# A change to a kernel

A Trainium2 kernel in Tile. Each change is traced through the code before it is run; then its result is given, and at the end why.

## The inputs

From the reference program:

~~~python
kernel_name = 'mk_conv_preact_d4_conv_nchw192_6d5073'
~~~

The reference program's inputs, by name, type and shape:

~~~text
x: float32 [2, 192, 96, 96]
L0_conv_w_reduce: float32 [180, 192]
L0_conv_b_reduce: float32 [180]
L0_conv_w_offset: float32 [360, 180]
L0_conv_b_offset: float32 [360]
L0_conv_w_dcnw: float32 [180, 180, 3, 3]
L0_conv_b_dcnw: float32 [180]
L0_conv_w_dcnh: float32 [180, 180, 3, 3]
L0_conv_b_dcnh: float32 [180]
L0_conv_w_expand: float32 [192, 180]
L0_conv_b_expand: float32 [192]
L0_conv_w_attn: float32 [2, 180]
L0_conv_b_attn: float32 [2]
L1_conv_merge_w: float32 [192, 192, 1, 1]
L1_conv_merge_b: float32 [192]
L2_conv_Wk: float32 [192, 192]
L2_conv_Wv: float32 [192, 192]
L2_conv_Wr: float32 [192, 192]
L2_conv_Wo: float32 [192, 192]
L2_conv_ln_g: float32 [192]
L2_conv_ln_b: float32 [192]
L2_conv_w_decay: float32 [192]
L2_conv_u: float32 [192]
L3_conv_W_in: float32 [768, 192]
L3_conv_conv_w: float32 [384, 1, 4]
L3_conv_conv_b: float32 [384]
L3_conv_W_x: float32 [44, 384]
L3_conv_W_dt: float32 [384, 12]
L3_conv_b_dt: float32 [384]
L3_conv_A_log: float32 [384, 16]
L3_conv_D: float32 [384]
L3_conv_W_out: float32 [192, 384]
~~~

## The kernel

This version passes the check below. Parts that the changes do not touch are left out, as marked.

~~~python
from contextlib import ExitStack
import concourse.bass as bass
from concourse import mybir
from concourse.masks import make_identity
F32 = mybir.dt.float32
I32 = mybir.dt.int32
AF = mybir.ActivationFunctionType
ALU = mybir.AluOpType
AX = mybir.AxisListType
PSUM = bass.MemoryType.PSUM
DRAM = bass.MemoryType.DRAM
B, C, H, W = 2, 192, 96, 96
HW = H * W
P = 128
CH = 96
CM, MH = 180, 90
G, CG, KK = 10, 18, 9
NS = 2 * G * KK
PITCH = 106
FRAME = 4
CW = 194
QW = 98
REACH = 2
PS = 4
WS = PS + 2 * REACH
WN = WS * WS
MIDDLE = (WS - 1) / 2
LT = P
TILES = ((8, 16), (4, 32), (32, 4))
STRIPS = 12
NT = STRIPS * 6 + 3 + 4
# ... lines 32 to 37 stand in the diff
N512 = HW // 512
KCH = -(-G * KK * CG // P)
EPS = 1e-5
DI, NST, DTR = 384, 16, 12
ND = DI // P
def rows_of(ap, n):
    return bass.AP(ap.tensor, ap.offset, [[0, n], [1, ap.size()]])
def halves(ap):
    return ap.rearrange("(k p) t -> p k t", k=2)
class Net:
    def __init__(self, tc, ctx, ins):
        self.tc, self.nc, self.ins = tc, tc.nc, ins
        nc = self.nc
        self.const = ctx.enter_context(tc.tile_pool(name="const", bufs=1))
        self.dram = ctx.enter_context(tc.tile_pool(name="dram", bufs=1, space=DRAM))
# ... lines 53 to 57 left out
    def load(self, name, shape, src=None, pool=None):
        t = (pool or self.const).tile(shape, F32, name=f"sb_{name}")
        self.nc.sync.dma_start(out=t, in_=self.ins[name] if src is None else src)
# ... lines 61 to 65 left out
    def gn(self, layer, b, stats):
# ... lines 67 to 69 left out
        with tc.tile_pool(name=f"gn{layer}{b}", bufs=1) as sm, tc.tile_pool(
# ... lines 71 to 95 left out
    def stats_of(self, src, b, stats):
        nc, tc = self.nc, self.tc
        with tc.tile_pool(name=f"st{b}", bufs=4 - 2 * b) as sb:
            for n in range(0, N512, 3):
                xt = sb.tile([CH, 2, 3 * 512], F32, name="xt")
# ... lines 101 to 107 left out
    def layer0(self, x, out):
        nc, tc, ins = self.nc, self.tc, self.ins
        new = [self.new_stats(1, b) for b in range(B)]
        with ExitStack() as ctx:
            wp = ctx.enter_context(tc.tile_pool(name="w0", bufs=1))
            xp_d, o_d, f_d, u_d, top = [], [], [], [], []
            for b in range(B):
                xp_d.append(self.dram.tile([PITCH, PITCH, CW], F32, name=f"xp_d{b}"))
                o_d.append(self.dram.tile([OB + HW + OA, 2 * NS], F32, name=f"o_d{b}"))
                f_d.append(self.dram.tile([2, CM, HW], F32, name=f"f_d{b}"))
                u_d.append(self.dram.tile([NT * LT, 2 * NS], F32, name=f"u_d{b}"))
                top.append(wp.tile([P, 8], F32, name=f"top{b}"))
# ... lines 120 to 122 left out
            with tc.tile_pool(name="wn0", bufs=1) as wn:
                first = self.new_stats(0, 0)
# ... lines 125 to 128 left out
                with tc.tile_pool(name="r0", bufs=4) as sb, tc.tile_pool(
                    name="r0p", bufs=6, space=PSUM
                ) as ps:
                    con = self.near_constants(wn, at_d)
# ... lines 133 to 144 left out
                with tc.tile_pool(name="r1", bufs=2) as sb:
# ... lines 146 to 165 left out
    def reduce_constants(self, wn, xp_d, o_d):
# ... lines 167 to 169 left out
        with tc.tile_pool(name="wr0", bufs=1) as wr, tc.tile_pool(
            name="wrp0", bufs=2, space=PSUM
        ) as ps:
# ... lines 173 to 222 left out
            for b in range(B):
                for lo, hi in ((0, F), (F + H, PITCH)):
                    rows = xp_d[b][lo:hi].rearrange("y x c -> (y x c)")
# ... lines 226 to 245 left out
    def reduce0(self, x, gn, wall, bias, xp_d, o_d, sb, ps, name, queue):
        nc = self.nc
        cut = (CM + 2 * NS) // 2
        def load(p0):
            xt = sb.tile([CH, 2, P], F32, name="xt")
            nc.sync.dma_start(out=xt, in_=halves(x)[:, :, p0 : p0 + P])
            return xt
        xt = load(0)
        for p0 in range(0, HW, P):
# ... lines 255 to 257 left out
            if p0 + P < HW:
                xt = load(p0 + P)
# ... lines 260 to 300 left out
        at = (first + (a - 1) * W - 1) * 2 * NS + 3 * a * c
# ... lines 302 to 306 left out
    def near_constants(self, wn, at_d):
        nc, tc, ins = self.nc, self.tc, self.ins
        con = {}
        base = wn.tile([P, len(TILES), 2, NS], F32, name="base")
        with tc.tile_pool(name="pl0", bufs=1) as tmp:
            lane = tmp.tile([P, 1], F32, name="lane")
# ... lines 313 to 322 left out
            def count(out, v, step, n):
# ... lines 324 to 328 left out
            at = tmp.tile([P, len(TILES), 4], F32, name="at")
            inner = tmp.tile([P, 2], F32, name="inner")
            whole = tmp.tile([P, 1], F32, name="whole")
            for kind, (rows, columns) in enumerate(TILES):
# ... lines 333 to 337 left out
                for a, (v, n) in enumerate(((row, rows), (column, columns))):
                    first = at[:, kind, 2 * a + 1 : 2 * a + 2]
# ... lines 340 to 366 left out
            for kind, (t0, n) in enumerate(((0, nt), (nt, 3), (nt + 3, 4))):
                for a in range(2):
                    nc.vector.tensor_tensor(
                        where[:, t0 : t0 + n, 2 * a : 2 * a + 2],
                        at[:, kind, 2 * a : 2 * a + 2].unsqueeze(1).to_broadcast([P, n, 2]),
                        corner[:, a, t0 : t0 + n].unsqueeze(2).to_broadcast([P, n, 2]),
# ... lines 373 to 375 left out
        con["base"] = base
        step = wn.tile([P, WS], F32, name="step")
        for w in range(WS):
            nc.vector.memset(step[:, w : w + 1], float(w))
        con["step"] = step
        num = wn.tile([P, NS], F32, name="num")
        ramp(num, [[1, NS]], 1)
        con["num"] = num
        numt = wn.tile([P, NT], F32, name="numt")
        ramp(numt, [[256, NT]], 0)
        con["numt"] = numt
        ones = wn.tile([P, 1], F32, name="ones")
        nc.vector.memset(ones, 1.0)
        con["ones"] = ones
        mid = wn.tile([P, 1], F32, name="mid")
        nc.vector.memset(mid, -MIDDLE)
        con["mid"] = mid
        one = wn.tile([1, P], F32, name="one")
# ... lines 394 to 410 stand in the diff
        for cv in range(2):
            for c in range(0, CM, CO):
                for half in range(2):
                    lo, hi = max(c, half * MH), min(c + CO, half * MH + MH)
                    if lo < hi:
                        nc.gpsimd.dma_start(
                            out=bo[cv * CO + lo - c : cv * CO + hi - c, c // CO : c // CO + 1],
                            in_=ins["b_dcn"][lo - half * MH : hi - half * MH, cv, half : half + 1],
                        )
        con["bo"] = bo
        return con
    def near0(self, b, xp_d, o_d, u_d, f_d, sums, far, top, con, aside=None):
        nc, tc = self.nc, self.tc
        with ExitStack() as ctx:
            sb = ctx.enter_context(tc.tile_pool(name=f"n0{b}", bufs=2))
# ... lines 426 to 432 stand in the diff
            tot = s1.tile([P, NO, STRIPS + 1], F32, name="tot")
            lst = s1.tile([P, NT, 8], F32, name="lst")
            origin = FRAME - REACH
            def positions(kind, tile, y0, x0):
                rows, columns = TILES[kind]
                raw = sb.tile([P, 2 * NS], F32, name="raw")
                if y0 + rows > H + PS:
                    rows = PS
                    nc.gpsimd.memset(raw, 0.0)
                nc.sync.dma_start(
                    out=raw[: rows * columns],
                    in_=bass.AP(
                        o_d.tensor,
                        o_d.offset + (OB + y0 * W + x0) * 2 * NS,
                        [[2 * NS * W, rows], [2 * NS, columns], [1, 2 * NS]],
                    ),
                )
                yield
                u = s4.tile([P, 2, NS], F32, name="u")
                nc.vector.tensor_tensor(
                    u.rearrange("p a (s t e) -> p t (a s) e", t=KK, e=2),
                    raw.rearrange("p (t s e) -> p t s e", t=KK, e=2),
                    con["base"][:, kind].rearrange("p a (s t e) -> p t (a s) e", t=KK, e=2),
                    ALU.add,
                )
                nc.sync.dma_start(
                    out=u_d[tile * LT : (tile + 1) * LT], in_=u.rearrange("p a s -> p (a s)")
                )
                yield u
                away = s1.tile([P, 2, NS], F32, name="away")
                nc.scalar.activation(away, u, AF.Abs, bias=con["mid"])
                yield
                out = s1.tile([P, NS], F32, name="out")
                nc.vector.tensor_tensor(out, away[:, 0], away[:, 1], ALU.max)
                nc.vector.scalar_tensor_tensor(
                    out, out, MIDDLE, con["num"], ALU.is_gt, ALU.mult
# ... lines 469 to 486 left out
            def windows(corners):
                xw = sb.tile([P, 8, XW], F32, name="xw")
                for i, (y, x) in enumerate(corners):
                    y, x = y + origin, x + origin
                    for e in range(2):
                        nc.gpsimd.dma_start(
                            out=xw[e * WN : (e + 1) * WN, i],
                            in_=xp_d[y : y + WS, x : x + WS, e * CM // 2 : e * CM // 2 + XW],
                        )
                return xw
            def products(h, g):
# ... lines 498 to 501 left out
                nc.vector.tensor_tensor(
                    sp.rearrange("p s (y x) -> p s y x", x=WS),
                    hy.unsqueeze(3).to_broadcast([P, n, WS, WS]),
                    hx.unsqueeze(2).to_broadcast([P, n, WS, WS]),
# ... lines 506 to 508 left out
            def turn(sp):
                n = 2 * KK
                st = ss.tile([P, n, LT], F32, name="st")
                for i, q0 in enumerate(range(0, n, 4)):
                    m = min(4, n - q0)
                    pt = pst.tile([P, 512], F32, name="pt").rearrange("p (s w) -> p s w", w=LT)
# ... lines 515 to 518 left out
                            self.ident,
                        )
                    if i % 2:
                        nc.vector.tensor_copy(st[:, q0 : q0 + m], pt[:, :m])
                    else:
                        nc.scalar.copy(st[:, q0 : q0 + m], pt[:, :m])
                return st
# ... lines 526 to 544 stand in the diff
                        pvs = [pst.tile([P, 512], F32, name="pt") for e in range(2)]
                    for h in range(nh):
                        win, r0, c0, nr, ncol, _, _ = patches[4 * h + i]
                        w = n * nr * ncol
                        for q in range(2):
                            pair, s0 = (q, 0) if l < 2 else (0, q * KK)
                            g = 2 * l + pair
                            lane = h * 64 + q * 32
                            for e in range(2):
                                nc.tensor.matmul(
                                    pvs[e][lane : lane + 32, j * w : (j + 1) * w],
                                    xw[e * WN : (e + 1) * WN, win, g * CG : g * CG + 32],
                                    sts[pair][e * WN : (e + 1) * WN].rearrange(
                                        "p s (r c) -> p s r c", c=TILES[kind][1]
                                    )[:, s0 : s0 + n, r0 : r0 + nr, c0 : c0 + ncol],
                                    start=True,
                                    stop=True,
                                    tile_position=(e * WN, lane),
                                )
                    if j + 1 < together:
# ... lines 565 to 630 stand in the diff
                r0, n = lo - first, hi - lo
                nc.vector.tensor_tensor(
                    fa[:, :, r0 : r0 + n, W:],
                    fa[:, :, r0 : r0 + n, W:],
                    ed[:, :, lo + 2 : hi + 2],
                    ALU.add,
                )
                rows = fa[:, :, r0 : r0 + n, 2 : 2 + W]
                nc.vector.tensor_reduce(tot[:, :, i], rows, AX.XY, ALU.add)
                for c in range(NO):
                    f = sb.tile([P, 8 * W], F32, name="f")
                    nc.gpsimd.tensor_scalar(
                        f[:, : n * W].rearrange("p (y x) -> p y x", x=W),
                        rows[:, c],
                        con["bo"][:, c : c + 1],
# ... lines 646 to 648 left out
                    for cv in range(2):
                        m = min(CO, CM - c * CO)
                        nc.gpsimd.dma_start(
                            out=f_d[cv, c * CO : c * CO + m, lo * W : hi * W],
                            in_=f[cv * CO : cv * CO + m, : n * W],
                        )
# ... lines 655 to 660 stand in the diff
                rows, columns = TILES[kind]
                for e in range(4 if kind == 2 else 3):
# ... lines 663 to 668 stand in the diff
                            (a, r, c, min(4, H + 2 - y), min(4, W + 2 - x), r, c)
                        )
                        corners.append((y - 1, x - 1))
                    size = (
                        min(rows, H + 2 - corners[0][0] - 1),
                        min(columns, W + 2 - corners[0][1] - 1),
                    )
                    tiles.append(
                        ((6 * i + 3 * j + e, nt + e, nt + 3 + e)[kind], corners, size, patches)
                    )
                return tiles
            def finish(kind, i, j, pf):
                if kind == 2:
                    nc.vector.tensor_copy(ed, pf)
                else:
                    ny, nx = pf.shape[2:]
                    to = fa[:, :, :ny, 48 * j : 48 * j + nx]
                    nc.vector.tensor_tensor(to, to, pf, ALU.add)
                if kind == 1 or j:
# ... lines 688 to 697 left out
            ctx.enter_context(
# ... lines 699 to 706 left out
            xws, us, hs, sps = {}, {}, {}, []
# ... lines 708 to 732 left out
            sts = {0: [turn(sps[0]), turn(sps[1])]}
            make(3)
            turned = 2
            conv, pf = iter(()), None
            def convolved(n, main, more):
                nonlocal pf
                (kind, i, j), e, tile = work[n]
                if e == 0:
                    ny, nx = ((8, 48), (2, 96), (H + 2, 2))[kind]
                    pf = psf.tile([P, NO, 512], F32, name="pf")[:, :, : (ny + 2) * (nx + 2)]
                    pf = pf.rearrange("p c (y x) -> p c y x", x=nx + 2)
                last = n + 1 == len(work) or work[n + 1][1] == 0
                for _ in convolve(pf, main, more, kind, e, split(kind, *tile[2:]), e == 0, last):
                    yield
                if last:
                    finish(kind, i, j, pf)
            for k, (n, l) in enumerate(stages):
                chunk, e, tile = work[n]
                size, patches = tile[2:]
                kind = chunk[0]
                if l == 0:
                    if n + 1 < len(work):
                        xws[n + 1] = windows(work[n + 1][2][1])
# ... lines 756 to 761 left out
                    hat = hatted(k + 3)
                    hs[k + 3] = next(hat)
                two = k + 1 < len(stages) and stages[k + 1][1] < 2
                if k + 1 < len(stages):
                    sts[k + 1] = [turn(sps[turned])]
                    turned += 1
# ... lines 768 to 784 stand in the diff
                if l == 1:
                    next(steps, None)
                    next(steps, None)
                if two:
                    sts[k + 1].append(turn(sps[turned]))
                    turned += 1
# ... lines 791 to 794 left out
                if l == 2:
                    next(where, None)
                    next(conv, None)
                    conv = convolved(n, main, more)
            for _ in conv:
                pass
            total = s1.tile([P, NO], F32, name="total")
            nc.vector.tensor_reduce(total, tot, AX.X, ALU.add)
            nc.vector.scalar_tensor_tensor(
                total, con["bo"], float(HW), total, ALU.mult, ALU.add
            )
            for c in range(NO):
                for cv in range(2):
                    m = min(CO, CM - c * CO)
                    nc.sync.dma_start(
                        out=sums[cv, c * CO : c * CO + m].unsqueeze(1),
                        in_=total[cv * CO : cv * CO + m, c : c + 1],
                    )
            more = s1.tile([P, 2], F32, name="more")
            nc.vector.tensor_reduce(
                more[:, 0:1], lst[:, :, 7:8].rearrange("p n o -> p (n o)"), AX.X, ALU.max
# ... lines 816 to 819 left out
            nc.vector.tensor_tensor(
                lst, lst, con["numt"].unsqueeze(2).to_broadcast([P, NT, 8]), ALU.add
# ... lines 822 to 836 left out
            nc.tensor.matmul(pm[:, 0:1], con["one"], m2, start=True, stop=True)
# ... lines 838 to 840 left out
    def far0(self, b, xp_d, o_d, f_d, sums_d):
        nc, tc, ins = self.nc, self.tc, self.ins
        S = G * KK
        with ExitStack() as ctx:
            wp = ctx.enter_context(tc.tile_pool(name=f"w0f{b}", bufs=1))
            sb = ctx.enter_context(tc.tile_pool(name=f"d0{b}", bufs=1))
            pst = ctx.enter_context(tc.tile_pool(name=f"d0t{b}", bufs=2, space=PSUM))
            psf = ctx.enter_context(tc.tile_pool(name=f"d0f{b}", bufs=2, space=PSUM))
# ... lines 849 to 853 left out
            wd = wp.tile([P, 2, KCH, CM], F32, name="wd")
            full = (KCH - 1) * P
            for cv in range(2):
                src = ins["w_dcn"][cv]
# ... lines 858 to 886 left out
            with tc.For_i(0, HW // P, 1) as ti:
# ... lines 888 to 896 left out
                place = sb.tile([P, 2, 1], F32, name="place")
# ... lines 898 to 927 left out
                wt = sb.tile([P, 2, 2, NS], F32, name="wt")
# ... lines 929 to 959 left out
                    val = sb.tile([P, S, CG], F32, name="val")
# ... lines 961 to 974 left out
                    pf = psf.tile([MH, 2, P], F32, name="pf")
# ... lines 976 to 989 left out
                    part = sb.tile([MH, 2, 1], F32, name="part")
# ... lines 991 to 1006 left out
        def new(shape=(), dt=F32):
# ... lines 1008 to 1032 left out
        def split(x, by):
            q = floor(scalar(x, 0.5, ALU.add, 1.0 / by, ALU.mult))
            return q, plus(q, -by, x)
# ... lines 1036 to 1048 left out
        lane = sm.tile([P, 1], F32, name="lane")
# ... lines 1050 to 1059 left out
        cv, rest = split(rest, 2 * KK)
        tap, odd = split(rest, 2)
        ky, kx = split(tap, 3)
# ... lines 1063 to 1066 left out
        first = plus(row, 2 * NS, s)
# ... lines 1068 to 1077 left out
        low = floor(pos)
        part = [None, both(pos, low, ALU.subtract)]
        part[0] = scalar(part[1], -1.0, ALU.mult, 1.0, ALU.add)
        spot, weight, inside, at = None, [], [], []
# ... lines 1082 to 1157 left out
    def expand0(self, b, x, out, f_d, sums, few, wex, bex, wat, bat, new):
        nc, tc = self.nc, self.tc
        T = 512
        with tc.tile_pool(name=f"e0{b}", bufs=3) as sb, tc.tile_pool(
            name=f"e0s{b}", bufs=1
        ) as sm, tc.tile_pool(name=f"e0p{b}", bufs=4, space=PSUM) as ps, tc.tile_pool(
            name=f"e0q{b}", bufs=1, space=PSUM
        ) as pa:
# ... lines 1166 to 1203 left out
            at = sm.tile([P, 2], F32, name="at")
# ... lines 1205 to 1208 left out
            extra = sm.tile([P, FEW, C], F32, name="extra")
# ... lines 1210 to 1231 left out
            for n in range(HW // T):
# ... lines 1233 to 1239 left out
                xt = sb.tile([CH, 2, T], F32, name="xt")
# ... lines 1241 to 1276 left out
    def layer1(self, x, out, stats):
        nc, tc = self.nc, self.tc
        R = 16
        T = R * W
        new = [self.new_stats(2, b) for b in range(B)]
        gns = [self.gn(1, b, stats[b]) for b in range(B)]
        with tc.tile_pool(name="w1", bufs=1) as wp, tc.tile_pool(
            name="l1", bufs=2
        ) as sb, tc.tile_pool(name="l1p", bufs=4, space=PSUM) as ps:
            wm = self.load_halves("w_merge", C, wp)
            bm = self.load("b_merge", [CH, 2], pool=wp)
            for b in range(B):
                for r in range(0, H, R):
                    lo, hi = max(r - 1, 0), min(r + R + 1, H)
                    i0, n = lo - (r - 1), hi - lo
                    xt = sb.tile([CH, 2, R + 2, W], F32, name="xt")
# ... lines 1293 to 1356 left out
    def layer2(self, x, out, stats):
        nc, tc, ins = self.nc, self.tc, self.ins
        T = 512
        NC = HW // T
        HP = P // 2
        FAR = 60.0
        new = [self.new_stats(3, b) for b in range(B)]
        gns = [self.gn(2, b, stats[b]) for b in range(B)]
        with ExitStack() as ctx:
            wp = ctx.enter_context(tc.tile_pool(name="w2", bufs=1))
            sb = ctx.enter_context(tc.tile_pool(name="l2", bufs=2))
            s3 = ctx.enter_context(tc.tile_pool(name="l2s", bufs=3))
# ... lines 1369 to 1374 stand in the diff
            pr = ctx.enter_context(tc.tile_pool(name="l2r", bufs=1, space=PSUM))
            pm = ctx.enter_context(tc.tile_pool(name="l2m", bufs=2, space=PSUM))
            plain = {n: self.load_halves(f"w_{n}", C, wp) for n in "kvr"}
            def packed(name):
                t = wp.tile([P, 2], F32, name=f"p_{name}")
                src = ins[name]
                nc.sync.dma_start(out=t[:CH, 0:1], in_=src[:, 0:1])
                nc.sync.dma_start(out=t[CH:, 0:1], in_=src[: P - CH, 1:2])
                for e in range(2):
                    nc.sync.dma_start(out=t[e * HP : (e + 1) * HP, 1:2], in_=src[P - CH :, 1:2])
# ... lines 1385 to 1389 left out
            nu = wp.tile([P, 2], F32, name="nu")
            nc.vector.tensor_scalar(nu, u, -1.0, None, ALU.mult)
# ... lines 1392 to 1401 left out
            def parts(g):
                if g < 2:
                    return [(slice(0, P), g)]
                return [(slice(e * HP, (e + 1) * HP), e) for e in range(2)]
            def center_one(g, h):
                pt = pm.tile([P, T], F32, name="pm")
                n = h(g)[0].shape[-1]
                for i in range(2):
                    for to, b in parts(g):
                        at, k = (slice(0, P), b) if i == 0 else (slice(b * HP, (b + 1) * HP), 2)
                        nc.tensor.matmul(
# ... lines 1413 to 1417 left out
                            tile_position=(at.start, to.start),
# ... lines 1419 to 1448 left out
            def project(pe, g, weight, rhs):
                for to, b in parts(g):
                    cols = slice(0, P) if g < 2 else slice(P, C)
                    for k in range(2):
                        nc.tensor.matmul(
# ... lines 1454 to 1458 left out
                            tile_position=(0, to.start),
# ... lines 1460 to 1479 left out
            ctx.enter_context(
# ... lines 1481 to 1494 left out
            got = [{} for _ in seq]
            xts = {}
            chunks = {}
            last = {}
            def load(i):
                back, c, g = seq[i]
# ... lines 1501 to 1507 stand in the diff
                back, c, g = seq[i]
                if back:
                    t = s4.tile([P, 3, T], F32, name="hv")
                    nc.sync.dma_start(out=t, in_=half_d[g, c])
                    got[i]["half"] = t
                    got[i]["v"] = t[:, 2]
# ... lines 1514 to 1534 left out
            def spans(i):
                return (slice(1, T + 1), slice(0, T)) if seq[i][0] else (slice(0, T), slice(1, T + 1))
            def carry(i):
                back, c, g = seq[i]
                opq = sb.tile([P, 3, T + 1], F32, name=f"opq{g}")
                first, end = (T, 0) if back else (0, T)
                if (back, g) in last:
                    nc.scalar.copy(opq[:, :, first], last[back, g][:, :, end])
                else:
                    nc.gpsimd.memset(opq[:, 0, first : first + 1], -1e38)
                    nc.gpsimd.memset(opq[:, 1:, first], 0.0)
                last[back, g] = opq
                got[i].update(opq=opq, first=first)
            def top(i):
                g = seq[i][2] // 2
                was, now = spans(i)
                opq, first, k = (got[i][n] for n in ("opq", "first", "k"))
                nc.vector.tensor_tensor_scan(
# ... lines 1553 to 1555 left out
                    opq[:, 0, first : first + 1],
# ... lines 1557 to 1561 left out
                got[i]["z"] = z
            def weight(i, name, pool, tile, scale, bias):
                g = seq[i][2] // 2
                t = sb.tile([P, T], F32, name="t")
                nc.scalar.activation(t, got[i]["z"], AF.Relu, bias=bias[:, g : g + 1], scale=scale)
                e = pool.tile([P, T], F32, name=tile)
# ... lines 1568 to 1580 stand in the diff
                nc.gpsimd.tensor_tensor(bv, got[i]["b"], got[i]["v"], ALU.mult)
                got[i]["bv"] = bv
            def sums(i):
                was, now = spans(i)
                opq, first, a = (got[i][n] for n in ("opq", "first", "a"))
                for j, add in ((2, got[i]["b"]), (1, got[i]["bv"])):
                    nc.vector.tensor_tensor_scan(
# ... lines 1588 to 1590 left out
                        opq[:, j, first : first + 1],
# ... lines 1592 to 1601 left out
            def own(i):
                eb, v = got[i]["eb"], got[i]["v"]
                ev = sb.tile([P, T], F32, name="ev")
                nc.gpsimd.tensor_tensor(ev, eb, v, ALU.mult)
                got[i]["ev"] = ev
            def ended(i):
                nd = got[i]["nd"]
                nc.gpsimd.tensor_tensor(nd[:, 1], nd[:, 1], got[i]["eb"], ALU.add)
# ... lines 1610 to 1613 left out
            def crossed(i):
                nd, half = got[i]["nd"], got[i]["half"]
                nc.gpsimd.tensor_tensor(half[:, 0], half[:, 0], nd[:, 1], ALU.mult)
                nc.gpsimd.tensor_tensor(nd[:, 1], nd[:, 1], half[:, 1], ALU.mult)
            def joined(i):
                nd, half = got[i]["nd"], got[i]["half"]
# ... lines 1620 to 1629 left out
            def added(i):
                nd, half = got[i]["nd"], got[i]["half"]
# ... lines 1632 to 1644 left out
            def tail(c):
# ... lines 1646 to 1653 left out
                for i in range(2):
                    for b in range(B):
                        half = slice(b * HP, (b + 1) * HP)
                        at, g = (slice(0, P), b) if i == 0 else (half, 2)
                        nc.tensor.matmul(
# ... lines 1659 to 1663 left out
                            tile_position=(at.start, half.start),
# ... lines 1665 to 1675 left out
                for b in range(B):
                    at = slice(b * HP, b * HP + 32)
                    nc.tensor.matmul(
# ... lines 1679 to 1683 left out
                        tile_position=(at.start, 0),
# ... lines 1685 to 1689 left out
                for m in range(2):
# ... lines 1691 to 1694 left out
                    for b in range(B):
                        at = slice(b * HP, (b + 1) * HP)
                        nc.tensor.matmul(
# ... lines 1698 to 1702 left out
                            tile_position=(at.start, 0),
# ... lines 1704 to 1776 left out
    def layer3(self, x, out, stats):
        nc, tc, ins = self.nc, self.tc, self.ins
        T = 512
        NC = HW // T
        NBC = 2 * NST
        NV = 4
        NQ = ND * NV
        gns = [self.gn(3, b, stats[b]) for b in range(B)]
        with ExitStack() as ctx:
            wp = ctx.enter_context(tc.tile_pool(name="w3", bufs=1))
# ... lines 1787 to 1835 left out
            with tc.tile_pool(name="l3z", bufs=1, space=PSUM) as pz:
# ... lines 1837 to 1848 left out
                    one = wp.tile([P, NV, ND, NST], F32, name="one")
# ... lines 1850 to 1890 left out
                xt = sb.tile([CH, 2, T], F32, name="xt")
# ... lines 1892 to 2204 left out
    place = np.arange(HW).reshape(-1, P).T
# ... lines 2206 to 2265 left out
~~~

## The check

Each version is built for the chip and then run in the instruction-level simulator with its race detector on. The run must end, and the outputs must be finite and agree with the reference within bounds. A version can fail by a data race, a semaphore race, a deadlock, NaN or inf, wrong values, a read of memory that it has not written, or a refusal by the build. The simulator fills memory that was never written with NaN and refuses most reads of bytes that still belong to an earlier tile. Tile gives a tile its slot at its first write; tiles of one tag take their slots in the order in which the code first writes them, while other ready work may be reordered; a deadlock over slots is found when the kernel is built.

## Change 1, to the kernel above

~~~diff
--- before.py
+++ after.py
@@ -32,6 +32,8 @@
 XW = 104
 OB, OA = 97, 291
 MAIN = 7
+REST = (G - MAIN) * CG
+HW1 = 9 * 8
 CO = 64
 NO = 3
 FEW = 4
@@ -394,17 +396,26 @@
         nc.vector.memset(one, 1.0)
         con["one"] = one
         wd = wn.tile([MAIN * CG, 2, KK, NO * CO], F32, name="wd")
-        wl = wn.tile([P, KK, NO * CO], F32, name="wl")
+        wl = wn.tile([P, 3, 3, NO * CO], F32, name="wl")
         nc.gpsimd.memset(wl, 0.0)
         nc.gpsimd.memset(wd[:, :, :, CM:], 0.0)
         for cv in range(2):
             src = ins["w_dcn"][cv].rearrange("(g t c) o -> g c t o", g=G, t=KK)
             for g in range(G):
-                at = g * CG if g < MAIN else cv * 64 + (g - MAIN) * CG
-                nc.gpsimd.dma_start(
-                    out=wd[at : at + CG, cv, :, :CM] if g < MAIN else wl[at : at + CG, :, :CM],
-                    in_=src[g],
-                )
+                if g < MAIN:
+                    at = (4 * (g // 4) + 2 * (g % 2) + g % 4 // 2) * CG
+                    nc.gpsimd.dma_start(out=wd[at : at + CG, cv, :, :CM], in_=src[g])
+                    continue
+                low = slice((g - MAIN) * CG, (g - MAIN + 1) * CG)
+                high = slice(64 + low.start, 64 + low.stop)
+                for lanes, slot, a in (
+                    ((high, 1, 0), (high, 2, 1), (low, 2, 2))
+                    if cv
+                    else ((high, 0, 0), (low, 0, 1), (low, 1, 2))
+                ):
+                    nc.gpsimd.dma_start(
+                        out=wl[lanes, slot, :, :CM], in_=src[g][:, 3 * a : 3 * a + 3]
+                    )
         con["wd"], con["wl"] = wd, wl
         bo = wn.tile([P, NO], F32, name="bo")
         nc.vector.memset(bo, 0.0)
@@ -426,7 +437,6 @@
             s1 = ctx.enter_context(tc.tile_pool(name=f"n0s{b}", bufs=1))
             ss = ctx.enter_context(tc.tile_pool(name=f"n0t{b}", bufs=3))
             s4 = ctx.enter_context(tc.tile_pool(name=f"n0u{b}", bufs=3))
-            sv = ctx.enter_context(tc.tile_pool(name=f"n0v{b}", bufs=3))
             sh = ctx.enter_context(tc.tile_pool(name=f"n0h{b}", bufs=3))
             pst = ctx.enter_context(tc.tile_pool(name=f"n0q{b}", bufs=5, space=PSUM))
             psf = ctx.enter_context(tc.tile_pool(name=f"n0f{b}", bufs=1, space=PSUM))
@@ -526,19 +536,18 @@
             def split(kind, size, patches):
                 rows, columns = size
                 n = (len(patches) + 3) // 4
-                return n, *((rows // n, columns) if kind != 1 else (rows, columns // n))
-            def sample(sts, xw, l, kind, parts, patches):
+                return n, *((rows // n, columns) if kind == 2 else (rows, columns // n))
+            def sample(sts, xw, l, kind, parts, patches, vals):
                 nh, rows, columns = parts
                 n = 2 * KK if l < 2 else KK
-                vals = []
-                for e in range(2):
-                    val = sv.tile([P, KK * LT], F32, name=f"val{e}")
-                    vals.append(
-                        val[:, : 2 * KK * rows * columns].rearrange(
-                            "p (s r c) -> p s r c", r=rows, c=columns
-                        )
-                    )
-                together = 1 if l < 2 else min(2, len(patches))
+                one = (rows + 1) * columns
+                outs = [
+                    val[:, : n * one]
+                    .rearrange("p (s w) -> p s w", w=one)[:, :, columns:]
+                    .rearrange("p s (r c) -> p s r c", c=columns)
+                    for val in vals
+                ]
+                together = 1 if l < 2 or kind < 2 else min(2, len(patches))
                 for i in range(min(4, len(patches))):
                     j = i % together
                     if j == 0:
@@ -565,66 +574,149 @@
                         continue
                     _, _, _, nr, ncol, vr, vc = patches[i + 1 - together]
                     for e in range(2):
-                        to = vals[e][: nh * 64, :n]
+                        to = outs[e][: nh * 64]
                         if kind == 2:
                             to = to[:, :, vr : vr + together * nr]
                             to = to.rearrange("p s (j r) c -> p j s (r c)", j=together)
-                        else:
-                            to = to[:, :, :, vc : vc + together * ncol]
-                            to = to.rearrange("p s r (j c) -> p j (s r) c", j=together)
+                            nc.scalar.copy(
+                                to,
+                                pvs[e][: nh * 64, : together * w].rearrange(
+                                    "p (j a b) -> p j a b", j=together, b=to.shape[3]
+                                ),
+                            )
+                            continue
                         nc.scalar.copy(
-                            to,
-                            pvs[e][: nh * 64, : together * w].rearrange(
-                                "p (j a b) -> p j a b", j=together, b=to.shape[3]
+                            to[:, :, vr : vr + nr, vc : vc + ncol],
+                            pvs[e][: nh * 64, :w].rearrange(
+                                "p (s r c) -> p s r c", r=nr, c=ncol
                             ),
                         )
-                return vals
-            def gathered(main, more, l, vals, nh):
-                for e in range(2):
-                    val = vals[e].rearrange("p s r c -> p s (r c)")
-                    for q in range(2):
-                        g = 4 * l + (2 * q if l < 2 else 0) + e
+            def gathered(main, more, n, l, vals, parts):
+                nh, rows, columns = parts
+                one = (rows + 1) * columns
+                size = KK * one
+                far_m, far_l = far_d[n % 2]
+                def stored(tile, *shape):
+                    names = "abcdefg"[: len(shape)]
+                    count = 1
+                    for m in shape:
+                        count *= m
+                    return tile[:count].rearrange(
+                        f"({' '.join(names)}) -> {' '.join(names)}",
+                        **dict(zip(names, shape)),
+                    )
+                if l < 2:
+                    to = stored(far_m, nh, 8, 32, 2 * size)
+                    for e in range(2):
+                        q = 4 * l + 2 * e
+                        nc.sync.dma_start(
+                            out=to[:, q : q + 2].rearrange("h q c n -> h (q c) n"),
+                            in_=vals[e][: nh * 64, : 2 * size],
+                        )
+                    if l == 0:
+                        return
+                    for h in range(nh):
+                        nc.sync.dma_start(out=main[:, h], in_=to[h, :MAIN, :CG])
+                    lanes = slice(0, CG)
+                else:
+                    to = stored(far_l, 2, nh, 2, 32, size)
+                    for e in range(2):
+                        nc.sync.dma_start(
+                            out=to[e].rearrange("h q c n -> (h q c) n"),
+                            in_=vals[e][: nh * 64, :size],
+                        )
+                    lanes = slice(CG, REST)
+                third = 3 * one
+                for cv in range(2):
+                    for high in range(2):
+                        first, last = ((1, 3), (0, 1), (2, 3), (0, 2))[2 * cv + high]
+                        slot = (0, 0, 2, 1)[2 * cv + high]
+                        w = (last - first) * third
+                        s0 = first * third + (0 if high else columns)
+                        into = more[64 * high + lanes.start : 64 * high + lanes.stop]
+                        into = into[:, :, slot * third : slot * third + w]
+                        if l < 2:
+                            s0 += cv * size
+                            nc.sync.dma_start(
+                                out=into,
+                                in_=bass.AP(
+                                    to.tensor,
+                                    to[0, MAIN].offset + s0,
+                                    [[2 * size, CG], [8 * 32 * 2 * size, nh], [1, w]],
+                                ),
+                            )
+                            continue
                         for h in range(nh):
-                            from_ = slice(h * 64 + q * 32, h * 64 + q * 32 + CG)
-                            if g < MAIN:
-                                nc.sync.dma_start(
-                                    out=main[g * CG : (g + 1) * CG, h], in_=val[from_]
-                                )
-                                continue
-                            for cv in range(2) if l < 2 else (q,):
-                                lane = cv * 64 + (g - MAIN) * CG
-                                s0 = cv * KK if l < 2 else 0
-                                nc.sync.dma_start(
-                                    out=more[lane : lane + CG, h], in_=val[from_, s0 : s0 + KK]
-                                )
+                            nc.sync.dma_start(
+                                out=into[:, h],
+                                in_=bass.AP(
+                                    to.tensor,
+                                    to[0, h, cv].offset + s0,
+                                    [[nh * 64 * size, 2], [size, CG], [1, w]],
+                                ),
+                            )
             def convolve(pf, main, more, kind, e, parts, first, last):
                 nh, rows, columns = parts
+                one = (rows + 1) * columns
                 todo = [(m, t) for m in range(NO) for t in range(KK)]
-                cut = len(todo) // 2
-                for l, part in ((0, todo[:cut]), (0, todo[cut:]), (1, todo)):
+                half = len(todo) // 2
+                def place(cv, m, ky, kx, h, extra):
+                    y, x = ((ky, 16 * e + kx), (ky, 32 * e + kx), (32 * e + ky, kx))[kind]
+                    to = pf[cv * CO : (cv + 1) * CO, m]
+                    if kind < 2:
+                        to = to[:, y : y + rows + extra, x : x + nh * columns]
+                        return to.rearrange("p r (h c) -> p h r c", h=nh)
+                    if h is None:
+                        to = to[:, y : y + nh * rows, x : x + columns]
+                        return to.rearrange("p (h r) c -> p h r c", h=nh)
+                    y += h * rows
+                    return to[:, y : y + rows + extra, x : x + columns].unsqueeze(1)
+                def blocks(ap, first, count):
+                    return ap[:, :, first * columns : (first + count) * columns].rearrange(
+                        "p h (r c) -> p h r c", c=columns
+                    )
+                for part in (todo[:half], todo[half:]):
                     for m, t in part:
-                        ky, kx = 2 - t // 3, 2 - t % 3
-                        y, x = ((ky, 16 * e + kx), (ky, 32 * e + kx), (32 * e + ky, kx))[kind]
                         for cv in range(2):
-                            at = slice(cv * 64, cv * 64 + (G - MAIN) * CG) if l else slice(0, MAIN * CG)
-                            wt = con["wl"][at, t] if l else con["wd"][:, cv, t]
-                            if kind == 1:
-                                to = pf[cv * CO : (cv + 1) * CO, m, y : y + rows, x : x + nh * columns]
-                                to = to.rearrange("p r (h c) -> p h r c", h=nh)
-                            else:
-                                to = pf[cv * CO : (cv + 1) * CO, m, y : y + nh * rows, x : x + columns]
-                                to = to.rearrange("p (h r) c -> p h r c", h=nh)
-                            took = more[at, :, t] if l else main[:, :, cv * KK + t]
+                            took = main[:, :, (cv * KK + t) * one : (cv * KK + t + 1) * one]
                             nc.tensor.matmul(
-                                to,
-                                wt[:, m * CO : (m + 1) * CO],
-                                took.rearrange("p h (r c) -> p h r c", c=columns),
-                                start=first and l == 0 and t == 0,
-                                stop=last and l == 1 and t == KK - 1,
+                                place(cv, m, 2 - t // 3, 2 - t % 3, None, 0),
+                                con["wd"][:, cv, t, m * CO : (m + 1) * CO],
+                                blocks(took, 1, rows),
+                                start=first and t == 0,
+                                stop=False,
                                 skip_group_check=True,
-                                tile_position=(at.start, cv * CO),
+                                tile_position=(0, cv * CO),
                             )
                     yield
+                for alone in range(2):
+                    for m in range(NO):
+                        for t in range(3):
+                            for h in range(nh) if kind == 2 and not alone else (None,):
+                                for cv in range(2):
+                                    at = 64 * cv * alone
+                                    lanes = slice(at, at + REST if alone else 64 + REST)
+                                    slot = 1 if alone else 2 * cv
+                                    took = more[lanes, :, (3 * slot + t) * one :][:, :, :one]
+                                    if h is not None:
+                                        took = took[:, h : h + 1]
+                                    nc.tensor.matmul(
+                                        place(
+                                            cv,
+                                            m,
+                                            2 * cv if alone else 1 - cv,
+                                            2 - t,
+                                            h,
+                                            1 - alone,
+                                        ),
+                                        con["wl"][lanes, slot, t, m * CO : (m + 1) * CO],
+                                        blocks(took, cv * alone, rows + 1 - alone),
+                                        start=False,
+                                        stop=last and alone == 1 and t == 2,
+                                        skip_group_check=True,
+                                        tile_position=(at, cv * CO),
+                                    )
+                yield
             def done(i, fa, ed):
                 first = 8 * i - 2
                 lo, hi = max(first, 0), min(first + 8, H)
@@ -655,6 +747,24 @@
             fa = s1.tile([P, 3, 10, W + 4], F32, name="fa")
             nc.gpsimd.memset(fa, 0.0)
             ed = s1.tile([P, 3, H + 4, 4], F32, name="ed")
+            roles = [
+                [
+                    s1.tile([P, (2 if l < 2 else 1) * KK * HW1], F32, name=f"val{l}{e}")
+                    for e in range(2)
+                ]
+                for l in range(3)
+            ]
+            mores = [s1.tile([P, 2 * KK * HW1], F32, name=f"more{i}") for i in range(2)]
+            for more in mores:
+                nc.gpsimd.memset(more, 0.0)
+            shapes = [None] * 3
+            far_d = [
+                (
+                    self.dram.tile([2 * 8 * 32 * 2 * KK * HW1], F32, name=f"far_m{b}{i}"),
+                    self.dram.tile([2 * 2 * 2 * 32 * KK * HW1], F32, name=f"far_l{b}{i}"),
+                )
+                for i in range(2)
+            ]
             nt = STRIPS * 6
             def plan(kind, i, j):
                 tiles = []
@@ -663,6 +773,8 @@
                     patches, corners = [], []
                     for a in range(8 if kind < 2 or e < 3 else 1):
                         r, c = a // (columns // 4) * 4, a % (columns // 4) * 4
+                        if kind == 0:
+                            r, c = a % 4 // 2 * 4, (a // 4 * 2 + a % 2) * 4
                         y = (8 * i, W, 32 * e)[kind] + r
                         x = (48 * j + 16 * e, 32 * e, W)[kind] + c
                         patches.append(
@@ -768,17 +880,21 @@
                     if l == 2:
                         next(where, None)
                     make(turned + 1)
+                parts = split(kind, size, patches)
+                one = (parts[1] + 1) * parts[2]
                 if l == 0:
-                    main = sb.tile([MAIN * CG, 2 * KK * LT], F32, name="main")
-                    more = sb.tile([P, KK * LT], F32, name="more")
-                    parts = split(kind, size, patches)
-                    half = parts[1] * parts[2]
+                    main = sb.tile([MAIN * CG, 2 * 2 * KK * HW1], F32, name="main")
+                    more = mores[n % 2]
                     main, more = (
-                        v[:, : parts[0] * m * half].rearrange("p (h s n) -> p h s n", s=m, n=half)
+                        v[:, : parts[0] * m * one].rearrange("p (h n) -> p h n", h=parts[0])
                         for v, m in ((main, 2 * KK), (more, KK))
                     )
-                vals = sample(sts.pop(k), xws[n], l, kind, parts, patches)
-                gathered(main, more, l, vals, parts[0])
+                if shapes[l] != (kind, parts):
+                    shapes[l] = (kind, parts)
+                    for val in roles[l]:
+                        nc.gpsimd.memset(val, 0.0)
+                sample(sts.pop(k), xws[n], l, kind, parts, patches, roles[l])
+                gathered(main, more, n, l, roles[l], parts)
                 next(hat, None)
                 next(hat, None)
                 next(conv, None)
@@ -1369,6 +1485,7 @@
             s4 = ctx.enter_context(tc.tile_pool(name="l2t", bufs=4))
             s1 = ctx.enter_context(tc.tile_pool(name="l2o", bufs=1))
             sy = ctx.enter_context(tc.tile_pool(name="l2y", bufs=2))
+            sx = ctx.enter_context(tc.tile_pool(name="l2x", bufs=3))
             pk = ctx.enter_context(tc.tile_pool(name="l2k", bufs=2, space=PSUM))
             pv = ctx.enter_context(tc.tile_pool(name="l2v", bufs=1, space=PSUM))
             pa = ctx.enter_context(tc.tile_pool(name="l2a", bufs=2, space=PSUM))
@@ -1501,7 +1618,7 @@
                 if g == 0:
                     xts[back, c] = []
                     for b in range(B):
-                        xt = sb.tile([CH, 2, T], F32, name=f"xt{b}")
+                        xt = sx.tile([CH, 2, T], F32, name=f"xt{b}")
                         nc.sync.dma_start(out=xt, in_=halves(x[b])[:, :, c * T : (c + 1) * T])
                         xts[back, c].append(xt)
             def load_half(i):
@@ -1568,13 +1685,13 @@
                 nc.scalar.activation(e, t, AF.Exp, scale=-1.0)
                 got[i][name] = e
             def weighted(i):
+                weight(i, "b", sb, "b2", -1.0, w)
                 if seq[i][0]:
-                    weight(i, "b", sb, "b2", -1.0, w)
+                    weight(i, "eb", sb, "eb", -1.0, nu)
                     weight(i, "a", pa, "e", 1.0, ew)
                 else:
-                    weight(i, "b", sb, "b2", -1.0, w)
                     weight(i, "a", pm, "pm", 1.0, ew)
-                weight(i, "eb", sb, "eb", -1.0, nu)
+                    weight(i, "eb", sb, "eb", -1.0, nu)
                 weight(i, "ea", pa, "e", 1.0, u)
             def times_v(i):
                 bv = sb.tile([P, T], F32, name="bv")
~~~

### Trace

1. The diff, hunk by hunk.
 - Constants: `REST = 54`, `HW1 = 72`.
 - Weights: `wl` becomes `[P, 3, 3, 192]`, the same bytes. The `wd` group order is permuted, and `wl` is filled by (lanes, slot, a).
 - The pool `sv` goes (tags val0, val1).
 - `split` and `sample` divide kinds 0 and 1 by columns, `vals` comes in from outside, and each block gains a leading pad row.
 - `gathered` goes SBUF to DRAM (`far_m`, `far_l`) to `main`/`more`.
 - `convolve` has new `place` and `blocks`, with paired taps from `more`.
 - Allocations in `s1`: `roles`, `mores`. `far_d` is new in DRAM.
 - `plan` changes the patch order for kind 0.
 - Main loop: `main` is resized, `more = mores[n % 2]`, memset on a new shape.
 - layer2: pool `sx` holds xt0/xt1, and `weighted` is reordered.

2. Do all shapes fit `HW1 = 72`?
 - Kind 0: size (8,16), parts (2,8,8), one = 9*8 = 72.
 - Kind 1: full rows of 4 would give 5*16 = 80, too many. But `min(rows, H + 2 - corners[0][0] - 1)` with corner y = 95 gives 2 rows, so parts are (2,2,16) and one = 48.
 - Kind 2: corner x = 95 gives 2 columns, so e<3 has (2,16,2) and one = 34; e=3 has (1,2,2) and one = 6.
 - The largest use is 18*72 = 1296 in val0/val1, 9*72 = 648 in val2, 2*18*72 = 2592 in `main`, 2*9*72 = 1296 in `more`. Each equals its allocation.
 - `far_m` needs 2*8*32*1296 and `far_l` 2*2*2*32*648, again exact.

3. Patch order. For kind 0, a = 0..3 gives (r,c) = (0,0),(0,4),(4,0),(4,4), and a = 4..7 gives the same with c+8. So h = a//4 is a half of 8 columns. `patches[i + 1 - together]` with together 1 uses vr, vc of half 0, both inside the 8x8 block. `win` = a still indexes `corners`, appended in the same order, and r0, c0 select positions in the st layout with row length 16. Consistent.

4. The copies in `sample`. `outs` skips the first `columns` of every block of length one. For kind 2, l = 2, w = 9*4*2 = 72 and together = 2; the view `p s (j r) c -> p j s (r c)` merges r and c because columns = ncol = 2. For kinds 0/1, `to[:, :, vr : vr + nr, vc : vc + ncol]` matches `(s r c)`. Widest PSUM use is 18*16 = 288 columns, inside one bank. Kind 2, e=3 has one patch, so the single trip copies immediately.

5. Are pad rows written before they are read? `if shapes[l] != (kind, parts)` runs the memsets over the whole of both tiles for the l before `sample` writes, including the first time (`None`). Copies of one shape never touch the pads, so these stay zero. The stores read only `2 * size` or `size` columns of `nh * 64` lanes; all 32 lanes of each quadrant are written by the matmuls.

6. Group order in DRAM. Lane h*64 + q*32 + c of val e goes to position 4l+2e+q. The old code named that block g = 4l+2q+e. The weight row is `4 * (g // 4) + 2 * (g % 2) + g % 4 // 2` = 4l+2e+q. For g = 4,5,6 the positions are 4,6,5, below 7; g = 7 is at 7, which is `MAIN`. `main[:, h]` takes positions 0..6 and 18 channels, 126 lanes. DMA operands here differ in shape (126 against 7 by 18), but existing loads pair `raw[: rows * columns]` with a three-level AP, so equal element order is accepted by that form.

7. When is `far_m` read? At l = 0 `gathered` stores positions 0..3 and returns; at l = 1 it stores 4..7 and then reads. All are Tile DRAM tiles, so read-after-write and reuse of `far_d[n % 2]` two tiles later get semaphores. Two DMAs on one queue are not ordered, the Trainium skill states in the DMA page, so this needs Tile's waits; raw `bass.AP(to.tensor, ...)` is the form already used on `o_d`, which is written by DMA too.

8. Does the shifted read run out? cv1 low, l = 1: s0 = size + 2*third + columns, w = third, ending at 2*size + columns. That is the next channel's first pad row. For channel 17 it is channel 18 of 32, written at the same time, with zeros. cv0 low ends at size + columns, the pad of cv1's first block. For l = 2 it ends at size + columns, again channel 18 at most. In bounds, written, zero.

9. Slots against weights.
 - `more`: low slots 0,1 = cv0 a=1,2; low 2 = cv1 a=2; high 0 = cv0 a=0; high 1,2 = cv1 a=0,1.
 - `wl`: cv0 gives (high,0,0),(low,0,1),(low,1,2); cv1 gives (high,1,0),(high,2,1),(low,2,2). Equal.
 - Lanes: g=7 at 0..17, g=8,9 at 18..53, from e stride `nh * 64 * size`. That is the stride of dim 0 of `to`. q is cv for l = 2, since `s0 = q * KK`.
 - Lanes 54..63 are inside the 118-lane contraction: `mores` is memset once and `wl` memset, so zero times zero, no NaN.

10. Output rows. The old rule puts tap a at y = 2 - a. Paired cv0: base 1; low row r lands at 1+r (a=1), high row r is at index r+1, hence 2+r (a=0). Paired cv1: base 0; low a=2 at r, high a=1 at r+1. Alone: cv0 low a=2 at 0 from block row 0; cv1 high a=0 at 2 from block row 1 (`cv * alone`). All agree. Bounds: kind 0 ends at 1+8+1 = 10 of 10 rows, and x at 32+2+16 = 50 of 50; kind 1 at 4 of 4 rows; kind 2, e=3, at 96+1+2+1 = 100 of 100. For kind 2 the paired matmuls run per h, so the overlapping row between halves is added by separate instructions.

11. PSUM flags. `start=first and t == 0` comes once per m and cv, first in `todo` order (13 entries, then 14), and clears one bank by two quadrants. Later writes overwrite clear elements or add. The main taps cover the whole frame. Do different row tiles collide? Alone taps sit at (0,0) and (64,64), on different output quadrants, as the old `(at.start, cv * CO)` did. The alone tap for cv1 shares PE rows 64..117 and columns with the preceding paired tap, so its tile cannot run beside that one on the same cells; cv0 likewise.

12. Generator count: two yields in the main halves and one after `alone`, three as before; each replacement of `conv` finds it equally far along. `main` is first written at l = 1, and its older reader, conv n-2, has been issued by then. `mores[n % 2]` has the same distance. No wait looks forward.

13. Space. Near pools: minus 27648 (`sv`) and 9216 (`more`), plus 25920 (roles), 10368 (mores) and 2304 (`main`): +1728 B a partition. layer2: two extra slots of 4096, +8192 B. Neither total can be formed with the allocations left out.

14. layer2. `xt0`, `xt1` move pools with one slot more. Backward order becomes b, eb, a, ea; the `pa` tag order a, ea is unchanged, and no consumer lies between the moved calls. Tag `t` is consumed at once by the Exp. No cycle arises.

15. Weighing: no fault was met. The riskiest access is the shifted raw AP that runs into the next channel; channel 18 of the 32 stored and the pad memset close it. What remains open is SBUF room and the 1-D DRAM tiles, on which the Trainium skill does not say. The forecast is a pass.

Verdict before the run: it passes the check (chance of passing: 77 in 100).

### Result

The version passed the check.

## Why change 1 passed

A near version read memory that it had not written, or went out of bounds:

~~~text
RuntimeError: Attempt to read data for sbuf tensor more_2307 (id: 320) accessed memory that's partially uninitialized
~~~

From that version to this one:

~~~diff
--- before.py
+++ after.py
@@ -755,4 +755,7 @@
                 for l in range(3)
             ]
+            mores = [s1.tile([P, 2 * KK * HW1], F32, name=f"more{i}") for i in range(2)]
+            for more in mores:
+                nc.gpsimd.memset(more, 0.0)
             shapes = [None] * 3
             far_d = [
@@ -882,5 +885,5 @@
                 if l == 0:
                     main = sb.tile([MAIN * CG, 2 * 2 * KK * HW1], F32, name="main")
-                    more = sb.tile([P, 2 * KK * HW1], F32, name="more")
+                    more = mores[n % 2]
                     main, more = (
                         v[:, : parts[0] * m * one].rearrange("p (h n) -> p h n", h=parts[0])
~~~

The easiest place to break is the paired tap in `convolve`. It contracts over `slice(at, at + REST if alone else 64 + REST)`, which is lanes 0 to 117 when `alone` is 0. `gathered` writes only lanes 0 to 53 and 64 to 117 of `more`: `slice(0, CG)` and `slice(CG, REST)`, each at offset 0 and at 64. Lanes 54 to 63 are therefore read by the matmul and written by no DMA.

In this version both `mores` tiles live in the `bufs=1` pool and are cleared whole, once, by `nc.gpsimd.memset(more, 0.0)`; `more = mores[n % 2]` then reuses the same bytes, and no later write touches those ten lanes. `wl` is also cleared there, so each product is zero times zero.

The near version took `more` from `sb.tile` for each tile, with no memset. Its message says `more_2307` "accessed memory that's partially uninitialized". The message names no reader; the paired matmul is the likely one, since the single taps read only lanes 0 to 53 or 64 to 117. Zero weights do not excuse the read: the check refuses a matmul that reads unwritten memory.

The old kernel contracted 54 lanes per half, so it never read the gap.

On a chip. No chip run of this version is shown, and a pass in the simulator leaves that open.

The trace in hindsight. Step 9 decided it: "Lanes 54..63 are inside the 118-lane contraction", closed by the memset of `mores`, which is exactly what the near version lacked. Step 15 ranked the shifted raw access pattern as riskier; step 8's bound for it recounts correctly. The pass settles the open doubt of step 13, where neither SBUF total could be formed, and the acceptance of the 1-D DRAM tiles left open in step 15. Step 12 rested partly on left-out lines of the stage loop.

To carry over. When a change widens a matmul's contraction to join two lane groups, list the lanes between them and find who writes them in each slot before the first read; zero weights on those lanes do not make the read legal in the check.
